# A change to a kernel

A Trainium2 kernel in Tile for eight cores. Each change is traced through the code before it is run; then its result is given, and at the end why.

## The inputs

From the reference program:

~~~python
kernel_name = 'mk_xattn_ffn_d1_seqx_r8_48dec6'
~~~

The reference program's inputs, by name, type and shape, before any split over the cores:

~~~text
x: bfloat16 [64, 64, 128]
ctx_1024: bfloat16 [64, 64, 128]
L0_xattn_Wq: bfloat16 [128, 128]
L0_xattn_bq: bfloat16 [128]
L0_xattn_Wk: bfloat16 [128, 128]
L0_xattn_bk: bfloat16 [128]
L0_xattn_Wv: bfloat16 [128, 128]
L0_xattn_bv: bfloat16 [128]
L0_xattn_Wo: bfloat16 [128, 128]
L0_xattn_bo: bfloat16 [128]
L0_ffn_gate_w: bfloat16 [8, 128]
L0_ffn_w1: bfloat16 [8, 128, 448]
L0_ffn_w2: bfloat16 [8, 448, 128]
L0_ffn_w3: bfloat16 [8, 128, 448]
~~~

## The kernel

This version passes the check below.

~~~python
import ml_dtypes
import numpy as np
import concourse.bass as bass
import concourse.tile as tile
from concourse import mybir
from concourse.libnrt import (
    PhysicalAddress,
    get_dma_mask_from_physical,
    logical_to_physical_core_id,
)
BF = mybir.dt.bfloat16
F32 = mybir.dt.float32
ALU = mybir.AluOpType
ACTF = mybir.ActivationFunctionType
AX = mybir.AxisListType
ENG = mybir.EngineType
NP = 4
EPS = 1e-5
CAP = 20
SCALE = float(1.0 / np.sqrt(8.0))
def input_shard_spec():
    eight = ("core_a", "core_b", "hbm")
    return {"x": (eight, None, None), "ctx_1024": (eight, None, None)}
def _constants():
    i = np.arange(128)
    ident = np.eye(128, dtype=np.float32)
    tri = ((i[:, None] // 64 == i[None, :] // 64) & (i[:, None] <= i[None, :])).astype(np.float32)
    kmask = np.repeat((i[:, None] // 8) % 8 == np.arange(8)[None, :], 64, axis=1).astype(np.float32)
    slot = np.arange(40)
    mine = slot[None, :] // CAP == i[:, None] // 64
    code = np.where(mine, slot[None, :] % CAP + 1, -1).astype(np.float32)
    codes = np.repeat(code[:, :, None], 8, axis=2).reshape(128, 320)
    first = np.concatenate([ident, -ident], axis=1).astype(ml_dtypes.bfloat16)
    third = np.concatenate([tri, codes], axis=1).astype(ml_dtypes.bfloat16)
    return first, kmask.astype(ml_dtypes.bfloat16), third
def kernel(tc, ins, outs):
    nc = tc.nc
    out = outs[0]
    V, S, G, T = nc.vector, nc.scalar, nc.gpsimd, nc.tensor
    first, second, third = _constants()
    c1_dram = nc.inline_tensor(first, name="consts_a")
    c2_dram = nc.inline_tensor(second, name="consts_b")
    c3_dram = nc.inline_tensor(third, name="consts_c")
    with (
        tc.sbuf_pool(name="keep", bufs=1) as keep,
        tc.sbuf_pool(name="work", bufs=2) as work,
        tc.psum_pool(name="psa", bufs=4) as psa,
        tc.psum_pool(name="psm", bufs=2) as psm,
        tc.psum_pool(name="psf", bufs=2) as psf,
    ):
        def bankA(shape, dt=F32):
            return psa.tile(shape, dt, tag="bankA", name="bankA")
        def bankM(shape, dt=F32):
            return psm.tile(shape, dt, tag="bankM", name="bankM")
        def bankF(shape, dt=F32):
            return psf.tile(shape, dt, tag="bankF", name="bankF")
        x_sb = keep.tile([128, NP, 128], BF, name="x_sb")
        c_sb = keep.tile([128, 2, 2, 128], BF, name="c_sb")
        c1 = keep.tile([128, 256], BF, name="c1")
        c2 = keep.tile([128, 512], BF, name="c2")
        c3 = keep.tile([128, 128 + 320], BF, name="c3")
        w_sb = keep.tile([128, 4, 128], BF, name="w_sb")
        bias = keep.tile([128, 3], BF, name="bias")
        bo = keep.tile([1, 128], BF, name="bo")
        gw = keep.tile([8, 128], BF, name="gw")
        w1 = keep.tile([128, 8, 512], BF, name="w1")
        w3 = keep.tile([128, 8, 512], BF, name="w3")
        w2 = keep.tile([128, 8, 4, 128], BF, name="w2")
        def tok(ap):
            return ap.rearrange("b s d -> (b s) d").rearrange("(p t) d -> t p d", t=128)
        def pairs(ap):
            return ap.rearrange("b s d -> (b s) d").rearrange("(h m y) d -> m h y d", m=128, y=2)
        xv, cv = tok(ins["x"]), pairs(ins["ctx_1024"])
        nc.sync.dma_start(out=c1[:], in_=c1_dram[:, :])
        nc.scalar.dma_start(out=c_sb[:], in_=cv)
        nc.sync.dma_start(out=x_sb[:, 0:2], in_=xv[:, 0:2])
        nc.scalar.dma_start(out=w_sb[:, 1, :], in_=ins["L0_xattn_Wk"][:, :])
        nc.sync.dma_start(out=bias[:, 1:2], in_=ins["L0_xattn_bk"][:].unsqueeze(1))
        nc.scalar.dma_start(out=w_sb[:, 0, :], in_=ins["L0_xattn_Wq"][:, :])
        nc.sync.dma_start(out=bias[:, 0:1], in_=ins["L0_xattn_bq"][:].unsqueeze(1))
        nc.sync.dma_start(out=c2[:], in_=c2_dram[:, :])
        nc.sync.dma_start(out=x_sb[:, 2:4], in_=xv[:, 2:4])
        nc.sync.dma_start(out=w_sb[:, 2, :], in_=ins["L0_xattn_Wv"][:, :])
        nc.sync.dma_start(out=w_sb[:, 3, :], in_=ins["L0_xattn_Wo"][:, :])
        nc.sync.dma_start(out=c3[:], in_=c3_dram[:, :])
        nc.gpsimd.dma_start(out=bias[:, 2:3], in_=ins["L0_xattn_bv"][:].unsqueeze(1))
        nc.gpsimd.dma_start(out=bo[:], in_=ins["L0_xattn_bo"][:].unsqueeze(0))
        nc.gpsimd.dma_start(out=gw[:], in_=ins["L0_ffn_gate_w"][:, :])
        for h in range(2):
            e = slice(4 * h, 4 * h + 4)
            nc.sync.dma_start(out=w1[:, e, 0:448], in_=ins["L0_ffn_w1"][e].rearrange("e d f -> d e f"))
            nc.sync.dma_start(out=w3[:, e, 0:448], in_=ins["L0_ffn_w3"][e].rearrange("e d f -> d e f"))
            for q in range(4):
                nc.sync.dma_start(
                    out=w2[:, 4 * h + q, 0:3],
                    in_=ins["L0_ffn_w2"][4 * h + q, 0:384].rearrange("(c p) d -> p c d", p=128),
                )
            nc.sync.dma_start(
                out=w2[0:64, e, 3], in_=ins["L0_ffn_w2"][e, 384:448].rearrange("e p d -> p e d")
            )
        S.preload_act_table_set("natural_log_exp_and_others")
        ident = c1[:, 0:128]
        nident = c1[:, 128:256]
        kmask = c2[:].rearrange("p (j k) -> p j k", j=8)
        tri = c3[:, 0:128]
        codes = c3[:, 128:448].rearrange("p (c e) -> p c e", e=8)
        warm = keep.tile([128, 512], BF, name="warm")
        eps = keep.tile([128, 1], F32, name="eps")
        vbd = keep.tile([128, 8, 8, 2, 9], BF, name="vbd")
        ones = keep.tile([1, 128], BF, name="ones")
        comb = keep.tile([128, NP, 8, 64], BF, name="comb")
        gbuf = [keep.tile([128, 4, 2, 64], BF, name=f"gbuf{k}") for k in range(3)]
        wT = keep.tile([128, 4, 128], BF, name="wT")
        cT = keep.tile([128, NP, 128], BF, name="cT")
        kT = keep.tile([128, NP, 128], BF, name="kT")
        kx = keep.tile([128, 8, 8, 64], BF, name="kx")
        qT = keep.tile([128, NP, 128], BF, name="qT")
        xT = keep.tile([128, NP, 128], BF, name="xT")
        xn = keep.tile([128, NP, 128], BF, name="xn")
        cb = keep.tile([1, 128], BF, name="cb")
        gT = keep.tile([128, 8], BF, name="gT")
        wqT, wkT, wvT, woT = (wT[:, n, :] for n in range(4))
        st1 = keep.tile([128, NP, 6], F32, name="st1")
        mv1 = keep.tile([128, NP, 2], F32, name="mv1")
        rs1 = keep.tile([128, NP], F32, name="rs1")
        x1 = keep.tile([128, NP, 128], BF, name="x1")
        xn2 = keep.tile([128, NP, 128], BF, name="xn2")
        lg = keep.tile([128, NP, 8], F32, name="lg")
        top = keep.tile([128, NP, 8], F32, name="top")
        sel = keep.tile([128, NP, 8], BF, name="sel")
        posk = keep.tile([128, NP, 8], BF, name="posk")
        disp = keep.tile([128, NP, 40, 8], BF, name="disp")
        xd = keep.tile([128, 2, 8, 2, 40], BF, name="xd")
        dl = keep.tile([128, NP, 8], F32, name="dl")
        ex = keep.tile([128, NP, 8], F32, name="ex")
        sm = keep.tile([128, NP], F32, name="sm")
        rsm = keep.tile([128, NP], F32, name="rsm")
        pr = keep.tile([128, NP, 8], BF, name="pr")
        cbT = keep.tile([128, 2, 8, 128], BF, name="cbT")
        ob = keep.tile([128, NP, 128], BF, name="ob")
        gath = keep.tile([128, 2, 8, 2, 128], BF, name="gath")
        def fills():
            V.memset(warm[:], 0.0)
            V.memset(eps[:], EPS)
            V.memset(vbd[:], 0.0)
            for j2 in range(2):
                V.memset(vbd[64 * j2 : 64 * j2 + 64, :, :, j2, 8:9], 1.0)
            V.memset(ones[:], 1.0)
            G.memset(w1[:, :, 448:512], 0.0)
            G.memset(w3[:, :, 448:512], 0.0)
            G.memset(w2[64:128, :, 3], 0.0)
            for g in gbuf:
                G.memset(g[:], 0.0)
            G.memset(comb[:], 0.0)
        def keep_warm(n):
            pz = bankM([128, 512])
            for k in range(n):
                T.matmul(pz[:], warm[:, 0:128], warm[:])
        def load_w(n):
            pw = bankM([128, 128], BF)
            T.transpose(pw[:], w_sb[:, n, :], ident)
            S.copy(wT[:, n], pw[:])
        def load_ctx(h):
            pc = bankF([128, 2, 128], BF)
            for y in range(2):
                T.transpose(pc[:, y, :], c_sb[:, h, y, :], ident)
            V.tensor_copy(
                cT[:, 2 * h : 2 * h + 2].rearrange("d p (b y i) -> d (p b) y i", b=2, y=2),
                pc[:].rearrange("d y (b i) -> d b y i", b=4),
            )
        def keys(p0, p1):
            n = p1 - p0
            pk = bankA([128, n, 128])
            T.matmul(pk[:].rearrange("d p t -> d (p t)"), wkT, cT[:, p0:p1].rearrange("d p t -> d (p t)"))
            S.activation(kT[:, p0:p1], pk[:], ACTF.Identity, bias=bias[:, 1:2])
        def mask_keys(eng, p):
            return eng.tensor_tensor(
                kx[:, 2 * p : 2 * p + 2],
                kT[:, p].rearrange("d (b k) -> d b k", b=2).unsqueeze(2).broadcast_to([128, 2, 8, 64]),
                kmask.unsqueeze(1).broadcast_to([128, 2, 8, 64]),
                ALU.mult,
            )
        def stats1(p0, p1):
            for p in range(p0, p1):
                V.bn_stats(st1[:, p], x_sb[:, p, :])
                V.bn_aggr(mv1[:, p], st1[:, p])
            S.activation(rs1[:, p0:p1], mv1[:, p0:p1, 1], ACTF.Ln, bias=eps[:])
            S.activation(rs1[:, p0:p1], rs1[:, p0:p1], ACTF.Exp, scale=-0.5)
        def norm1(p):
            V.tensor_scalar(
                xn[:, p, :], x_sb[:, p, :], mv1[:, p, 0:1], rs1[:, p : p + 1], ALU.subtract, ALU.mult
            )
        def queries(p0, p1):
            n = p1 - p0
            px = bankF([128, n, 128], BF)
            for p in range(p0, p1):
                T.transpose(px[:, p - p0, :], xn[:, p, :], ident)
            S.copy(xT[:, p0:p1], px[:])
            pq = bankA([128, n, 128])
            T.matmul(pq[:].rearrange("d p t -> d (p t)"), wqT, xT[:, p0:p1].rearrange("d p t -> d (p t)"))
            S.activation(qT[:, p0:p1], pq[:], ACTF.Identity, bias=bias[:, 0:1])
        def values():
            pv = bankA([128, 8, 8, 8])
            for b in range(8):
                cols = cT[:].rearrange("d p t -> d (p t)")[:, 64 * b : 64 * b + 64]
                for j2 in range(2):
                    T.matmul(
                        pv[64 * j2 : 64 * j2 + 64, b],
                        cols,
                        wvT.rearrange("d (h j e) -> d h j e", j=2, e=8)[:, :, j2],
                    )
            for j2 in range(2):
                r = slice(64 * j2, 64 * j2 + 64)
                S.copy(vbd[r, :, :, j2, 0:8], pv[r])
        def out_bias():
            pcb = bankM([1, 128])
            T.matmul(pcb[:], bias[:, 2:3], woT)
            V.tensor_tensor(cb[:], pcb[:], bo[:], ALU.add)
            pg = bankM([128, 8], BF)
            T.transpose(pg[:], gw[:], ident[0:8, 0:8])
            V.tensor_copy(gT[:], pg[:])
        A = [dict() for p in range(NP)]
        def scores(p):
            a = A[p]
            a["sc"] = [bankA([128, 8, 64]) for r in range(2)]
            for b2 in range(2):
                for r in range(2):
                    rows = slice(64 * r, 64 * r + 64)
                    T.matmul(
                        a["sc"][r][64 * b2 : 64 * b2 + 64],
                        qT[rows, p, 64 * b2 : 64 * b2 + 64],
                        kx[rows, 2 * p + b2].rearrange("d j k -> d (j k)"),
                    )
            a["mx"] = work.tile([128, 2, 8], BF, name="mx", tag="mx")
            a["pT"] = work.tile([128, 2, 4, 2, 64], BF, name="pT", tag="pT")
        def maxes(p, r):
            V.tensor_reduce(A[p]["mx"][:, r], A[p]["sc"][r][:], AX.X, ALU.max)
        def scores_t(p):
            a = A[p]
            a["st"] = [bankA([128, 4, 2, 64]) for r in range(2)]
            for jp in range(4):
                for b2 in range(2):
                    for r in range(2):
                        rows = slice(64 * r, 64 * r + 64)
                        T.matmul(
                            a["st"][r][:, jp, b2],
                            kx[rows, 2 * p + b2, 2 * jp : 2 * jp + 2].rearrange("d j k -> d (j k)"),
                            qT[rows, p, 64 * b2 : 64 * b2 + 64],
                            start=jp == 0 and b2 == 0,
                            stop=False,
                        )
        def expo(p, r):
            a = A[p]
            for jp in range(4):
                for j2 in range(2):
                    h = 2 * jp + j2
                    T.matmul(
                        a["st"][r][64 * j2 : 64 * j2 + 64, jp],
                        a["mx"][:, r, h : h + 1].broadcast_to([128, 64]),
                        nident,
                        start=False,
                        stop=jp == 3,
                    )
            S.activation(a["pT"][:, r], a["st"][r][:], ACTF.Exp, scale=SCALE)
        def av(p, r):
            a = A[p]
            if r == 0:
                a["po"] = bankM([128, 8, 2, 9])
            for jp in range(4):
                for b2 in range(2):
                    T.matmul(
                        a["po"][64 * b2 : 64 * b2 + 64, 4 * r + jp],
                        a["pT"][:, r, jp, b2],
                        vbd[:, 2 * p + b2, 4 * r + jp].rearrange("k j d -> k (j d)"),
                    )
        def norm(p):
            a = A[p]
            rec = work.tile([128, 8, 2], F32, name="rec", tag="rec")
            V.reciprocal(rec[:], a["po"][:, :, :, 8])
            a["on"] = work.tile([128, 8, 2, 8], BF, name="on", tag="on")
            V.tensor_tensor(
                a["on"][:],
                a["po"][:, :, :, 0:8],
                rec[:].unsqueeze(3).broadcast_to([128, 8, 2, 8]),
                ALU.mult,
            )
        def turn_o(p):
            a = A[p]
            pot = bankM([128, 128], BF)
            T.transpose(pot[:], a["on"][:].rearrange("q h j d -> q (h j d)"), ident)
            a["oT"] = work.tile([128, 128], BF, name="oT", tag="oT")
            S.copy(a["oT"][:], pot[:])
        def project(p):
            a = A[p]
            a["py"] = bankF([128, 128])
            T.matmul(a["py"][:], ident, x_sb[:, p, :], start=True, stop=False)
            T.matmul(a["py"][:], ones[:], cb[:], start=False, stop=False)
            T.matmul(a["py"][:], a["oT"][:], woT, start=False, stop=True)
        def stats2(p):
            a = A[p]
            st2 = work.tile([128, 6], F32, name="ln_st", tag="ln_st")
            a["mv"] = work.tile([128, 2], F32, name="ln_mv", tag="ln_mv")
            V.bn_stats(st2[:], a["py"][:])
            V.bn_aggr(a["mv"][:], st2[:])
        def rstd2(p):
            a = A[p]
            a["rs"] = work.tile([128, 1], F32, name="ln_rs", tag="ln_rs")
            S.activation(a["rs"][:], a["mv"][:, 1:2], ACTF.Ln, bias=eps[:])
            S.activation(a["rs"][:], a["rs"][:], ACTF.Exp, scale=-0.5)
            S.copy(x1[:, p, :], a["py"][:])
        def norm2(p):
            a = A[p]
            nb = work.tile([128, 1], F32, name="ln_nb", tag="ln_nb")
            V.scalar_tensor_tensor(nb[:], a["mv"][:, 0:1], -1.0, a["rs"][:], ALU.mult, ALU.mult)
            S.activation(xn2[:, p, :], a["py"][:], ACTF.Identity, bias=nb[:], scale=a["rs"][:])
        def turn_x(p):
            a = A[p]
            pxt = bankF([128, 128], BF)
            T.transpose(pxt[:], xn2[:, p, :], ident)
            a["x2T"] = work.tile([128, 128], BF, name="x2T", tag="x2T")
            S.copy(a["x2T"][:], pxt[:])
        def logits(p):
            plg = bankF([128, 8])
            T.matmul(plg[:], A[p]["x2T"][:], gT[:])
            V.tensor_copy(lg[:, p], plg[:])
            V.max(top[:, p, :], lg[:, p, :])
        sh = [128, 2, 8]
        def select(h):
            hp = slice(2 * h, 2 * h + 2)
            V.tensor_tensor(sel[:, hp], lg[:, hp], top[:, hp, 1:2].broadcast_to(sh), ALU.is_ge)
            V.tensor_tensor(dl[:, hp], lg[:, hp], top[:, hp, 0:1].broadcast_to(sh), ALU.subtract)
            S.activation(ex[:, hp], dl[:, hp], ACTF.Exp)
            ppos = bankM([128, 2, 8])
            T.matmul(ppos[:], tri, sel[:, hp])
            V.tensor_tensor(posk[:, hp], ppos[:], sel[:, hp], ALU.mult)
        def dispatch(p):
            V.tensor_tensor(
                disp[:, p],
                posk[:, p].unsqueeze(1).broadcast_to([128, 40, 8]),
                codes,
                ALU.is_equal,
            )
            pd = bankA([128, 40, 8])
            T.matmul(pd[:], xn2[:, p, :], disp[:, p])
            S.copy(xd[:, p // 2, :, p % 2, :], pd[:].rearrange("d c e -> d e c"))
        def probs(h):
            hp = slice(2 * h, 2 * h + 2)
            V.tensor_reduce(sm[:, hp], ex[:, hp], AX.X, ALU.add)
            V.reciprocal(rsm[:, hp], sm[:, hp])
            V.tensor_tensor(pr[:, hp], ex[:, hp], rsm[:, hp].unsqueeze(2).broadcast_to(sh), ALU.mult)
            for p in (2 * h, 2 * h + 1):
                G.tensor_tensor(
                    comb[:, p, :, 0:40],
                    disp[:, p].rearrange("t c e -> t e c"),
                    pr[:, p].unsqueeze(2).broadcast_to([128, 8, 40]),
                    ALU.mult,
                )
        def combine_weights(h):
            pct = bankM([128, 8, 128], BF)
            for p2 in range(2):
                for e in range(8):
                    T.transpose(pct[64 * p2 : 64 * p2 + 64, e, :], comb[:, 2 * h + p2, e, :], ident)
            V.tensor_copy(cbT[:, h], pct[:])
        X = [dict() for k in range(16)]
        PF = [None, None]
        def residual(h):
            PF[h] = [bankF([128, 128]) for p2 in range(2)]
            for p2 in range(2):
                T.matmul(PF[h][p2][:], ident, x1[:, 2 * h + p2, :], start=True, stop=False)
        def hidden(k):
            h, e = divmod(k, 8)
            a = X[k]
            a["h1"] = bankA([128, 4, 80])
            a["h3"] = bankA([128, 4, 80])
            rhs = xd[:, h, e].rearrange("d p c -> d (p c)")
            for c in range(4):
                T.matmul(a["h1"][:, c, :], w1[:, e, 128 * c : 128 * c + 128], rhs)
            for c in range(4):
                T.matmul(a["h3"][:, c, :], w3[:, e, 128 * c : 128 * c + 128], rhs)
        def gate(k):
            a = X[k]
            sl = work.tile([128, 4, 80], BF, name="sl", tag="sl")
            S.activation(sl[:], a["h1"][:], ACTF.Silu)
            a["g"] = gbuf[k % 3]
            V.tensor_tensor(
                a["g"][:, :, :, 0:40],
                a["h3"][:].rearrange("f k (p c) -> f k p c", p=2),
                sl[:].rearrange("f k (p c) -> f k p c", p=2),
                ALU.mult,
            )
        def down(k):
            a, e = X[k], k % 8
            pe = bankM([128, 128])
            for c in range(4):
                T.matmul(
                    pe[:], a["g"][:, c].rearrange("f p c -> f (p c)"), w2[:, e, c, :],
                    start=c == 0, stop=c == 3,
                )
            a["eo"] = work.tile([128, 128], BF, name="eo", tag="eo")
            S.copy(a["eo"][:], pe[:])
        def combine(k):
            h, e = divmod(k, 8)
            for p2 in range(2):
                r = slice(64 * p2, 64 * p2 + 64)
                T.matmul(PF[h][p2][:], cbT[r, h, e, :], X[k]["eo"][r, :], start=False, stop=e == 7)
        def finish(h):
            S.copy(ob[:, 2 * h, :], PF[h][0][:])
            V.tensor_copy(ob[:, 2 * h + 1, :], PF[h][1][:])
        rows = out.rearrange("b s d -> (b s) d").rearrange("(r h p t) d -> t h r p d", r=8, h=2, t=128)
        def gather(cc, h):
            arr = cc.sems[h]
            hp = slice(2 * h, 2 * h + 2)
            for arm in tc.SwitchCoreId([ENG.Pool, ENG.SP], n=256):
                rank = arm.logical % 8
                if rank == 0:
                    nc.sync.dma_start(out=rows[:, h, 0], in_=ob[:, hp])
                    inc = 0
                    for r in range(1, 8):
                        src = logical_to_physical_core_id(
                            arm.logical % 128 + r, arm.node_id_4 & 1, trn_type="TRN2"
                        )
                        inc += get_dma_mask_from_physical(src, arm.pa.phys).bit_count()
                    if h == 0:
                        cc.wait_entry_barrier(synchronizes=[gath[:]])
                    cc.wait_inc(arr, inc, acquire=[gath[:, h]])
                    for p in range(2):
                        nc.sync.dma_start(out=rows[:, h, 1:8, p], in_=gath[:, h, 1:8, p])
                else:
                    root = logical_to_physical_core_id(
                        arm.logical % 128 - rank, arm.node_id_4 & 1, trn_type="TRN2"
                    )
                    to = PhysicalAddress.from_phys(root, node_id=arm.node_id_4)
                    cc.remote_dma(
                        gath[:, h, rank], ob[:, hp], remote_sem=arr, pid=to.pnc, routing_id=to.rid,
                        dma_engine_mask=get_dma_mask_from_physical(arm.pa.phys, root),
                    )
        fills()
        with tc.manual_schedule(engines={ENG.PE, ENG.Activation, ENG.DVE}):
            keep_warm(5)
            load_w(1)
            load_ctx(0)
            load_ctx(1)
            keys(0, 1)
            stats1(0, 1)
            load_w(0)
            keys(1, 2)
            norm1(0)
            queries(0, 1)
            mask_keys(V, 0)
            stats1(1, 2)
            norm1(1)
            scores(0)
            keys(2, 4)
            dve_keys = mask_keys(V, 1)
            queries(1, 2)
            scores_t(0)
            load_w(2)
            for p in (2, 3):
                i = mask_keys(G, p)
                tc.add_manual_dep(
                    i.ins,
                    dve_keys.ins.name,
                    mybir.DependencyInfo(mybir.DependencyClass.Sync, mybir.DependencyReason.DATA),
                    reason="shared port",
                )
            values()
            load_w(3)
            for i in range(NP):
                maxes(i, 0)
                expo(i, 0)
                if i > 0:
                    norm(i - 1)
                    turn_o(i - 1)
                else:
                    stats1(2, 4)
                maxes(i, 1)
                expo(i, 1)
                if i == 0:
                    norm1(2)
                    norm1(3)
                    out_bias()
                if i > 1:
                    norm2(i - 2)
                if i > 0:
                    project(i - 1)
                if i + 1 < NP:
                    scores(i + 1)
                av(i, 0)
                if i == 0:
                    queries(2, 4)
                if i > 0:
                    stats2(i - 1)
                    rstd2(i - 1)
                if i > 1:
                    turn_x(i - 2)
                if i + 1 < NP:
                    scores_t(i + 1)
                av(i, 1)
                if i > 1:
                    logits(i - 2)
            norm(3)
            turn_o(3)
            norm2(2)
            project(3)
            turn_x(2)
            stats2(3)
            rstd2(3)
            logits(2)
            norm2(3)
            select(0)
            turn_x(3)
            dispatch(0)
            dispatch(1)
            logits(3)
            probs(0)
            select(1)
        with tc.collective(replica_groups=[list(range(8))], shared_outs=[gath[:]], sems=2) as cc:
            with tc.manual_schedule(engines={ENG.PE, ENG.Activation, ENG.DVE}):
                residual(0)
                hidden(0)
                dispatch(2)
                dispatch(3)
                hidden(1)
                gate(0)
                probs(1)
                combine_weights(0)
                for k in range(16):
                    if k + 1 < 16:
                        gate(k + 1)
                    down(k)
                    if k + 2 < 16:
                        hidden(k + 2)
                    if k > 0:
                        combine(k - 1)
                    if k == 4:
                        combine_weights(1)
                    if k == 8:
                        finish(0)
                        residual(1)
                combine(15)
                finish(1)
            gather(cc, 0)
            gather(cc, 1)
~~~

## The check

Each version is built for the chip and then run in the instruction-level simulator with its race detector on. The run must end, and the outputs must be finite and agree with the reference within bounds. A version can fail by a data race, a semaphore race, a deadlock, NaN or inf, wrong values, a read of memory that it has not written, or a refusal by the build. The simulator fills memory that was never written with NaN and refuses most reads of bytes that still belong to an earlier tile. Tile gives a tile its slot at its first write; tiles of one tag take their slots in the order in which the code first writes them, while other ready work may be reordered; a deadlock over slots is found when the kernel is built.

## Change 1, to the kernel above

~~~diff
--- before.py
+++ after.py
@@ -134,6 +134,7 @@
         dl = keep.tile([128, NP, 8], F32, name="dl")
         ex = keep.tile([128, NP, 8], F32, name="ex")
         sm = keep.tile([128, NP], F32, name="sm")
+        ebase = keep.tile([128, NP, 8], F32, name="ebase")
         rsm = keep.tile([128, NP], F32, name="rsm")
         pr = keep.tile([128, NP, 8], BF, name="pr")
         cbT = keep.tile([128, 2, 8, 128], BF, name="cbT")
@@ -142,6 +143,7 @@
         def fills():
             V.memset(warm[:], 0.0)
             V.memset(eps[:], EPS)
+            G.memset(ebase[:], float(np.e))
             V.memset(vbd[:], 0.0)
             for j2 in range(2):
                 V.memset(vbd[64 * j2 : 64 * j2 + 64, :, :, j2, 8:9], 1.0)
@@ -305,8 +307,7 @@
         def rstd2(p):
             a = A[p]
             a["rs"] = work.tile([128, 1], F32, name="ln_rs", tag="ln_rs")
-            S.activation(a["rs"][:], a["mv"][:, 1:2], ACTF.Ln, bias=eps[:])
-            S.activation(a["rs"][:], a["rs"][:], ACTF.Exp, scale=-0.5)
+            G.tensor_scalar(a["rs"][:], a["mv"][:, 1:2], EPS, -0.5, ALU.add, ALU.pow)
             S.copy(x1[:, p, :], a["py"][:])
         def norm2(p):
             a = A[p]
@@ -329,7 +330,7 @@
             hp = slice(2 * h, 2 * h + 2)
             V.tensor_tensor(sel[:, hp], lg[:, hp], top[:, hp, 1:2].broadcast_to(sh), ALU.is_ge)
             V.tensor_tensor(dl[:, hp], lg[:, hp], top[:, hp, 0:1].broadcast_to(sh), ALU.subtract)
-            S.activation(ex[:, hp], dl[:, hp], ACTF.Exp)
+            G.tensor_tensor(ex[:, hp], ebase[:, hp], dl[:, hp], ALU.pow)
             ppos = bankM([128, 2, 8])
             T.matmul(ppos[:], tri, sel[:, hp])
             V.tensor_tensor(posk[:, hp], ppos[:], sel[:, hp], ALU.mult)
~~~

### Trace

1. Hunks in order.
 - A new `keep` tile `ebase`, [128, 4, 8] F32, 128 bytes per partition, bufs=1.
 - `fills()` gains `G.memset(ebase[:], float(np.e))` on GpSimd.
 - `rstd2` drops its Ln and Exp on ScalarE. One `G.tensor_scalar` now goes from `a["mv"][:, 1:2]` to `a["rs"]`, tag `ln_rs`.
 - `select` drops its Exp on ScalarE. A `G.tensor_tensor` pow takes `ebase[:, hp]` and `dl[:, hp]` into `ex[:, hp]`.
 - No PSUM bank or explicit semaphore is altered.

2. Memory of each new operand. `a["mv"]` is a `work` tile in SBUF, written by `V.bn_aggr(a["mv"][:], st2[:])`. `a["rs"]` is SBUF, [128,1] F32. `ex`, `dl` and `ebase` are `keep` tiles in SBUF. The Trainium skill's PSUM page bars GpSimd from PSUM; `a["py"]` is still touched only by S and V. That rule is kept.

3. Shapes. `a["mv"][:, 1:2]` is [128,1], matching `rs`. With h=0, hp=0:2, so `ebase`, `dl` and `ex` slices are each [128,2,8]. With h=1, hp=2:4, again [128,2,8] and inside NP=4. All are F32 and start on 4-byte multiples.

4. Does anyone write `ebase` before its read? The memset covers the whole tile, and `fills()` is called before the first manual block. Its only readers are the two pow instructions. Both are on GpSimd and work on the same partitions, so each core reads only what it wrote itself. The tile dependency also orders them.

5. Arithmetic of `rstd2`. (var + 1e-5) then pow -0.5 is 1/sqrt(var+eps). The former chain gave exp(-0.5·ln(var+eps)), the same value. The variance is non-negative and eps positive, so the base is above zero: no NaN, no infinity. Operand order: op0 add with EPS, op1 pow with -0.5, stream value as base. That is the order `norm1` uses for `ALU.subtract, ALU.mult`.

6. Arithmetic of `select`. in0 is `ebase` (2.71828), in1 is `dl` = lg - top1, at most 0. In0 pow in1 is e^dl, in (0,1]. The maximum entry gives e^0 = 1, so `sm` is at least 1 and the reciprocal is finite. Swapped operands would take a power of a non-positive base, but in0 as left operand agrees with `subtract` in the same function, whose result must be lg - top.

7. Slots of `ln_rs`, bufs=2. rstd2(0) at i=1 writes slot 0. At i=2 norm2(0) reads it, then rstd2(1) writes slot 1. At i=3 norm2(1) reads slot 1, then rstd2(2) takes slot 0, whose last reader norm2(0) has been issued already. After the loop norm2(2) precedes rstd2(3), which takes slot 1. `ln_mv` runs the same way; its readers are now G and V. No slot is wanted before its release can happen.

8. Can the queues form a cycle? GpSimd is outside `engines={ENG.PE, ENG.Activation, ENG.DVE}`, so its order is the scheduler's. rstd2(p) on G needs only stats2(p) on V. `V.scalar_tensor_tensor(nb...)` in norm2(p) comes later in V's order. In select(0), V writes `dl`, G writes `ex`, and V first reads `ex` in probs(0), after posk and both dispatches. ex(1) needs dl(1), issued on V after probs(0), which itself waits only for ex(0). The comb products need `pr` and `disp`, both earlier on V. Every edge points forward in the text, and no G instruction needs a V, S or PE instruction placed behind a waiter on it.

9. Cross-engine orders that the removed activations gave. `rs` is read by V in `nb` and by S as `scale=a["rs"][:]`; both now wait on G through tile tracking. `S.copy(x1...)` reads only `py`. The bank of `py` is read by V in stats2, then S: those pairs are unchanged.

10. Are activation tables hurt? `stats1` still uses Ln and Exp and `expo` uses Exp, so `natural_log_exp_and_others` is still needed. Silu is only in `gate`. Nothing loses its table. `eps` is still written and is still used in stats1.

11. Do G and V stall each other on the shared port? The lock serialises them and costs time only. The manual dependency on `dve_keys` stays. The `[128,1]` and 16-element operations are brief.

12. Is `ALU.pow` allowed on GpSimd, in tensor_scalar and in tensor_tensor? The Trainium skill does not say. The form is regular: F32 in and out, immediates as fp32, no integer dtype. It is the only place where a refusal could come.

13. Weighing. Values, slots, order and space (128 bytes more) all close. The riskiest new access is the GpSimd pow over `ebase` and `dl` into `ex`. It is closed by the full memset in `fills()` and by `V.tensor_tensor(dl...)` ahead of it. The forecast is a pass, with the leftover doubt on the engine's acceptance of pow.

Verdict before the run: it passes the check (chance of passing: 77 in 100).

### Result

The version was refused by the build.

~~~text
AssertionError: tensor_scalar on nc.gpsimd: op0=add and op1=pow must each be one of bypass, add, subtract, mult, max, min, is_equal, is_gt, is_ge, is_le, is_lt, the Pool engine's TENSOR_SCALAR op set (neuron-cc: NCC_IXCG966 "Instruction engine check failed (Pool)"; a bit-vector op pair is a Vector-engine-only form there, NCC_IBIR766). not_equal and the bit-vector ops run on nc.vector.tensor_scalar; divide, pow, mod and abs_max on neither engine's tensor_scalar
~~~

## Why change 1 failed

Another version passed the same check. Against the failing version:

~~~diff
--- before.py
+++ after.py
@@ -135,6 +135,7 @@
         ex = keep.tile([128, NP, 8], F32, name="ex")
         sm = keep.tile([128, NP], F32, name="sm")
         ebase = keep.tile([128, NP, 8], F32, name="ebase")
+        mhalf = keep.tile([128, 1], F32, name="mhalf")
         rsm = keep.tile([128, NP], F32, name="rsm")
         pr = keep.tile([128, NP, 8], BF, name="pr")
         cbT = keep.tile([128, 2, 8, 128], BF, name="cbT")
@@ -144,6 +145,7 @@
             V.memset(warm[:], 0.0)
             V.memset(eps[:], EPS)
             G.memset(ebase[:], float(np.e))
+            G.memset(mhalf[:], -0.5)
             V.memset(vbd[:], 0.0)
             for j2 in range(2):
                 V.memset(vbd[64 * j2 : 64 * j2 + 64, :, :, j2, 8:9], 1.0)
@@ -307,7 +309,8 @@
         def rstd2(p):
             a = A[p]
             a["rs"] = work.tile([128, 1], F32, name="ln_rs", tag="ln_rs")
-            G.tensor_scalar(a["rs"][:], a["mv"][:, 1:2], EPS, -0.5, ALU.add, ALU.pow)
+            G.tensor_scalar(a["rs"][:], a["mv"][:, 1:2], EPS, None, ALU.add)
+            G.tensor_tensor(a["rs"][:], a["rs"][:], mhalf[:], ALU.pow)
             S.copy(x1[:, p, :], a["py"][:])
         def norm2(p):
             a = A[p]
~~~

The build refuses the instruction that `rstd2` issues: `G.tensor_scalar(a["rs"][:], a["mv"][:, 1:2], EPS, -0.5, ALU.add, ALU.pow)`. The rule comes from the message: on `nc.gpsimd`, each of a tensor_scalar's two ops must be one of bypass, add, subtract, mult, max, min, is_equal, is_gt, is_ge, is_le, is_lt. Here op0 `ALU.add` is in that set and op1 `ALU.pow` is not, so the assertion stops the build. The message adds that pow is allowed on neither engine's tensor_scalar. The first `rstd2` call in the code is rstd2(0), reached at i=1 of the attention loop, before any `select`.

The repair keeps the add alone, `G.tensor_scalar(a["rs"][:], a["mv"][:, 1:2], EPS, None, ALU.add)`. It moves the power to `G.tensor_tensor(a["rs"][:], a["rs"][:], mhalf[:], ALU.pow)`, with `mhalf` filled by `G.memset(mhalf[:], -0.5)`. The value is still (var + eps) to the power -0.5. This is a cure, since the forbidden form is gone and the arithmetic remains. The failing version's other pow, `G.tensor_tensor(ex[:, hp], ebase[:, hp], dl[:, hp], ALU.pow)`, stands in the passing version as well, so the limit that bites here belongs to tensor_scalar.

On a chip. The build refuses this version, so no program exists and nothing reaches a chip.

The trace in hindsight. Step 12 went wrong. It asked whether `ALU.pow` is allowed on GpSimd "in tensor_scalar and in tensor_tensor" and then leaned on "The form is regular: F32 in and out". Regular dtypes alone do not show which ops an instruction form takes. The two forms were also judged together, though they have different op sets: the message refuses the first and the passing version uses the second.

The printed code gave a hint. Its only two-op tensor_scalar, in `norm1`, runs on V with `ALU.subtract, ALU.mult`, and no pow appears anywhere before the change. Step 5 borrowed that call for operand order only. The full op list is printed nowhere before the message.

Step 13 then ranked the pow over `ebase` and `dl` as the riskiest access, while the fault lay in the `rstd2` line. Steps 5 and 6 on values hold as arithmetic, and step 12 did name the one place a refusal could come from. Step 2 has a slip that changes nothing: `a["py"]` is touched not only by S and V, since the matmuls of `project` write it on TensorE, but GpSimd still never touches it.

To carry over. When a change moves an activation to a GpSimd ALU op, check the op against the set of that exact instruction form: by this message pow is refused in tensor_scalar, while the passing version builds with it in a GpSimd tensor_tensor.
